# Starting credit for the two batch hand-back semaphores, `x2_ready` and `out_ready`, in the front and tail loops

A Trainium2 kernel in raw Bass, reviewed for correctness before it was run.

## The reference

~~~python
import numpy as np
import jax
import jax.numpy as jnp
def _softmax(x, axis=-1):
    return jax.nn.softmax(x, axis=axis)
def _gelu(x):
    return jax.nn.gelu(x, approximate=True)
def _silu(x):
    return jax.nn.silu(x)
def _sigmoid(x):
    return jax.nn.sigmoid(x)
def _layernorm(x, axis=-1, eps=1e-05):
    m = jnp.mean(x, axis=axis, keepdims=True)
    v = jnp.var(x, axis=axis, keepdims=True)
    return (x - m) / jnp.sqrt(v + eps)
def _scatter_add(tgt, idx, src, axis=0):
    return tgt.at[idx].add(src)
def _segment_sum(src, seg, n):
    return jax.ops.segment_sum(src, seg, n)
kernel_name = 'mk_adj_resnorm_d4_adj_r2_af9d91'
def setup_inputs(seed: int=0):
    np.random.seed(seed)
    _w = jnp.asarray
    def _rec_inputs():
        import jax
        import jax.numpy as jnp
        _gk = jax.random.key(seed)
        x = 7.22e-05 + 1 * jax.random.normal(jax.random.fold_in(_gk, 1), (64, 128, 128), jnp.float32)
        _a = jax.random.bernoulli(jax.random.fold_in(_gk, 2), 0.0625, (64, 128, 128))
        _a = jnp.logical_or(_a, jnp.swapaxes(_a, -1, -2))
        _a = jnp.logical_or(_a, jnp.eye(128, dtype=bool))
        _af = _a.astype(jnp.float32)
        _af = _af * jax.random.uniform(jax.random.fold_in(_gk, 3), (64, 128, 128), jnp.float32, 0.05, 1)
        adj = _af
        return (x, adj)
    x, adj = _rec_inputs()
    def _L0_gnn_setup():
        import jax, jax.numpy as jnp
        import numpy as np
        B, K, H = (32, 512, 128)
        LN_EPS = 1e-05
        def layer_norm(x, gamma, beta):
            mu = jnp.mean(x, axis=-1, keepdims=True)
            var = jnp.mean(jnp.square(x - mu), axis=-1, keepdims=True)
            return (x - mu) * jax.lax.rsqrt(var + LN_EPS) * gamma + beta
        key = jax.random.key(seed)
        k1, k2, k3, k4 = jax.random.split(key, 4)
        x = jax.random.normal(k1, (B, K, H), dtype=jnp.float32)
        adj = jax.random.uniform(k2, (B, K, K), dtype=jnp.float32)
        s = 1.0 / np.sqrt(H)
        W_rel = jax.random.normal(k3, (H, H), dtype=jnp.float32) * s
        b_rel = jnp.zeros((H,), dtype=jnp.float32)
        W_root = jax.random.normal(k4, (H, H), dtype=jnp.float32) * s
        ln_gamma = jnp.ones((H,), dtype=jnp.float32)
        ln_beta = jnp.zeros((H,), dtype=jnp.float32)
        return {'x': x, 'adj': adj, 'W_rel': W_rel, 'b_rel': b_rel, 'W_root': W_root, 'ln_gamma': ln_gamma, 'ln_beta': ln_beta}
    _L0_gnn_all = _L0_gnn_setup()
    _L0_gnn_in = {k: v for k, v in _L0_gnn_all.items() if k in ('W_rel', 'b_rel', 'W_root', 'ln_gamma', 'ln_beta')}
    del _L0_gnn_all
    def _L1_gnn_setup():
        import jax, jax.numpy as jnp
        import numpy as np
        from jax import lax
        DIM = 128
        EPS = 1e-05
        def _bn(h, g, b, m, v):
            scale = g / jnp.sqrt(v + EPS)
            return h * scale[None, :, None] + (b - m * scale)[None, :, None]
        def _conv1d(h, w, pad):
            return lax.conv_general_dilated(h, w, window_strides=(1,), padding=[(pad, pad)], dimension_numbers=('NCH', 'OIH', 'NCH'))
        key = jax.random.key(seed)
        ks = jax.random.split(key, 16)
        bs, n, d = (16, 1024, DIM)
        s = 0.05
        return {'x': jax.random.normal(ks[0], (bs, n, d), jnp.float32), 'mask': jnp.ones((bs, n, n), jnp.float32), 'w_se': jax.random.normal(ks[1], (3, d), jnp.float32) * s, 'b_se': jnp.zeros((3,), jnp.float32), 'conv1_w': jax.random.normal(ks[2], (d, d, 1), jnp.float32) * s, 'bn1_g': jnp.ones((d,), jnp.float32), 'bn1_b': jnp.zeros((d,), jnp.float32), 'bn1_m': jnp.zeros((d,), jnp.float32), 'bn1_v': jnp.ones((d,), jnp.float32), 'conv2_w': jax.random.normal(ks[3], (d, d, 17), jnp.float32) * s, 'bn2_g': jnp.ones((d,), jnp.float32), 'bn2_b': jnp.zeros((d,), jnp.float32), 'bn2_m': jnp.zeros((d,), jnp.float32), 'bn2_v': jnp.ones((d,), jnp.float32), 'w_msg': jax.random.normal(ks[4], (d, d), jnp.float32) * s, 'b_msg': jnp.zeros((d,), jnp.float32), 'w_ih': jax.random.normal(ks[5], (3 * d, 2 * d), jnp.float32) * s, 'b_ih': jnp.zeros((3 * d,), jnp.float32), 'w_hh': jax.random.normal(ks[6], (3 * d, d), jnp.float32) * s, 'b_hh': jnp.zeros((3 * d,), jnp.float32)}
    _L1_gnn_all = _L1_gnn_setup()
    _L1_gnn_in = {k: v for k, v in _L1_gnn_all.items() if k in ('w_se', 'b_se', 'conv1_w', 'bn1_g', 'bn1_b', 'bn1_m', 'bn1_v', 'conv2_w', 'bn2_g', 'bn2_b', 'bn2_m', 'bn2_v', 'w_msg', 'b_msg', 'w_ih', 'b_ih', 'w_hh', 'b_hh')}
    del _L1_gnn_all
    def _L2_gnn_setup():
        import jax, jax.numpy as jnp
        import numpy as np
        B, N, IN_DIM, HIDDEN, OUT_DIM = (32, 512, 128, 256, 128)
        key = jax.random.key(seed)
        k1, k2, k3, k4 = jax.random.split(key, 4)
        features = jax.random.normal(k1, (B, N, IN_DIM), dtype=jnp.float32)
        A = jax.random.uniform(k2, (B, N, N), dtype=jnp.float32)
        A = 0.5 * (A + jnp.swapaxes(A, -1, -2))
        lim0 = np.sqrt(6.0 / (IN_DIM + HIDDEN))
        lim1 = np.sqrt(6.0 / (HIDDEN + OUT_DIM))
        W0 = jax.random.uniform(k3, (HIDDEN, IN_DIM), minval=-lim0, maxval=lim0, dtype=jnp.float32)
        b0 = jnp.zeros((HIDDEN,), dtype=jnp.float32)
        W1 = jax.random.uniform(k4, (OUT_DIM, HIDDEN), minval=-lim1, maxval=lim1, dtype=jnp.float32)
        b1 = jnp.zeros((OUT_DIM,), dtype=jnp.float32)
        return {'features': features, 'A': A, 'W0': W0, 'b0': b0, 'W1': W1, 'b1': b1}
    _L2_gnn_all = _L2_gnn_setup()
    _L2_gnn_in = {k: v for k, v in _L2_gnn_all.items() if k in ('W0', 'b0', 'W1', 'b1')}
    del _L2_gnn_all
    def _L3_gnn_setup():
        import jax, jax.numpy as jnp
        import numpy as np
        D_IN = 128
        D_HID = 256
        key = jax.random.key(seed)
        k1, k2, k3, k4, k5, k6 = jax.random.split(key, 6)
        x = jax.random.normal(k1, (8, 2048, D_IN), dtype=jnp.float32)
        adj = jax.random.uniform(k2, (8, 2048, 2048), dtype=jnp.float32)
        s1 = 1.0 / np.sqrt(D_IN)
        s2 = 1.0 / np.sqrt(D_HID)
        W1 = jax.random.uniform(k3, (D_IN, D_HID), dtype=jnp.float32, minval=-s1, maxval=s1)
        b1 = jax.random.uniform(k4, (D_HID,), dtype=jnp.float32, minval=-s1, maxval=s1)
        W2 = jax.random.uniform(k5, (D_HID, D_IN), dtype=jnp.float32, minval=-s2, maxval=s2)
        b2 = jax.random.uniform(k6, (D_IN,), dtype=jnp.float32, minval=-s2, maxval=s2)
        eps = jnp.zeros((1,), dtype=jnp.float32)
        return {'x': x, 'adj': adj, 'eps': eps, 'W1': W1, 'b1': b1, 'W2': W2, 'b2': b2}
    _L3_gnn_all = _L3_gnn_setup()
    _L3_gnn_in = {k: v for k, v in _L3_gnn_all.items() if k in ('eps', 'W1', 'b1', 'W2', 'b2')}
    del _L3_gnn_all
    return {'x': x, 'adj': adj, 'L0_gnn_W_rel': _L0_gnn_in['W_rel'], 'L0_gnn_b_rel': _L0_gnn_in['b_rel'], 'L0_gnn_W_root': _L0_gnn_in['W_root'], 'L0_gnn_ln_gamma': _L0_gnn_in['ln_gamma'], 'L0_gnn_ln_beta': _L0_gnn_in['ln_beta'], 'L1_gnn_w_se': _L1_gnn_in['w_se'], 'L1_gnn_b_se': _L1_gnn_in['b_se'], 'L1_gnn_conv1_w': _L1_gnn_in['conv1_w'], 'L1_gnn_bn1_g': _L1_gnn_in['bn1_g'], 'L1_gnn_bn1_b': _L1_gnn_in['bn1_b'], 'L1_gnn_bn1_m': _L1_gnn_in['bn1_m'], 'L1_gnn_bn1_v': _L1_gnn_in['bn1_v'], 'L1_gnn_conv2_w': _L1_gnn_in['conv2_w'], 'L1_gnn_bn2_g': _L1_gnn_in['bn2_g'], 'L1_gnn_bn2_b': _L1_gnn_in['bn2_b'], 'L1_gnn_bn2_m': _L1_gnn_in['bn2_m'], 'L1_gnn_bn2_v': _L1_gnn_in['bn2_v'], 'L1_gnn_w_msg': _L1_gnn_in['w_msg'], 'L1_gnn_b_msg': _L1_gnn_in['b_msg'], 'L1_gnn_w_ih': _L1_gnn_in['w_ih'], 'L1_gnn_b_ih': _L1_gnn_in['b_ih'], 'L1_gnn_w_hh': _L1_gnn_in['w_hh'], 'L1_gnn_b_hh': _L1_gnn_in['b_hh'], 'L2_gnn_W0': _L2_gnn_in['W0'], 'L2_gnn_b0': _L2_gnn_in['b0'], 'L2_gnn_W1': _L2_gnn_in['W1'], 'L2_gnn_b1': _L2_gnn_in['b1'], 'L3_gnn_eps': _L3_gnn_in['eps'], 'L3_gnn_W1': _L3_gnn_in['W1'], 'L3_gnn_b1': _L3_gnn_in['b1'], 'L3_gnn_W2': _L3_gnn_in['W2'], 'L3_gnn_b2': _L3_gnn_in['b2']}
def reference(x, adj, L0_gnn_W_rel, L0_gnn_b_rel, L0_gnn_W_root, L0_gnn_ln_gamma, L0_gnn_ln_beta, L1_gnn_w_se, L1_gnn_b_se, L1_gnn_conv1_w, L1_gnn_bn1_g, L1_gnn_bn1_b, L1_gnn_bn1_m, L1_gnn_bn1_v, L1_gnn_conv2_w, L1_gnn_bn2_g, L1_gnn_bn2_b, L1_gnn_bn2_m, L1_gnn_bn2_v, L1_gnn_w_msg, L1_gnn_b_msg, L1_gnn_w_ih, L1_gnn_b_ih, L1_gnn_w_hh, L1_gnn_b_hh, L2_gnn_W0, L2_gnn_b0, L2_gnn_W1, L2_gnn_b1, L3_gnn_eps, L3_gnn_W1, L3_gnn_b1, L3_gnn_W2, L3_gnn_b2):
    import jax
    import jax.numpy as jnp
    def _L0_gnn_ref(x, adj, W_rel, b_rel, W_root, ln_gamma, ln_beta):
        import jax, jax.numpy as jnp
        import numpy as np
        B, K, H = (32, 512, 128)
        LN_EPS = 1e-05
        def layer_norm(x, gamma, beta):
            mu = jnp.mean(x, axis=-1, keepdims=True)
            var = jnp.mean(jnp.square(x - mu), axis=-1, keepdims=True)
            return (x - mu) * jax.lax.rsqrt(var + LN_EPS) * gamma + beta
        h = layer_norm(x, ln_gamma, ln_beta)
        agg = jnp.einsum('bij,bjh->bih', adj, h)
        conv = jnp.einsum('bkh,ho->bko', agg, W_rel) + b_rel + jnp.einsum('bkh,ho->bko', h, W_root)
        return x + jax.nn.relu(conv)
    def _L1_gnn_ref(x, mask, w_se, b_se, conv1_w, bn1_g, bn1_b, bn1_m, bn1_v, conv2_w, bn2_g, bn2_b, bn2_m, bn2_v, w_msg, b_msg, w_ih, b_ih, w_hh, b_hh):
        import jax, jax.numpy as jnp
        import numpy as np
        from jax import lax
        DIM = 128
        EPS = 1e-05
        def _bn(h, g, b, m, v):
            scale = g / jnp.sqrt(v + EPS)
            return h * scale[None, :, None] + (b - m * scale)[None, :, None]
        def _conv1d(h, w, pad):
            return lax.conv_general_dilated(h, w, window_strides=(1,), padding=[(pad, pad)], dimension_numbers=('NCH', 'OIH', 'NCH'))
        d = x.shape[-1]
        xc = jnp.transpose(x, (0, 2, 1))
        h = _bn(_conv1d(xc, conv1_w, 0), bn1_g, bn1_b, bn1_m, bn1_v)
        h = jax.nn.relu(h)
        h = _bn(_conv1d(h, conv2_w, 8), bn2_g, bn2_b, bn2_m, bn2_v)
        x_conv = jnp.transpose(jax.nn.relu(h + xc), (0, 2, 1))
        s = x @ w_se.T + b_se
        sq = jnp.sum(s * s, axis=-1)
        dist = sq[:, :, None] + sq[:, None, :] - 2.0 * jnp.einsum('bnd,bmd->bnm', s, s)
        A = jnp.exp(-dist) * mask
        msg = jax.nn.relu(x @ w_msg.T + b_msg)
        x_nmp = jnp.einsum('bnm,bmd->bnd', A, msg)
        x_in = jnp.concatenate([x_conv, x_nmp], axis=-1)
        gi = x_in @ w_ih.T + b_ih
        gh = x @ w_hh.T + b_hh
        gi_r, gi_z, gi_n = (gi[..., :d], gi[..., d:2 * d], gi[..., 2 * d:])
        gh_r, gh_z, gh_n = (gh[..., :d], gh[..., d:2 * d], gh[..., 2 * d:])
        r = jax.nn.sigmoid(gi_r + gh_r)
        z = jax.nn.sigmoid(gi_z + gh_z)
        nn_ = jnp.tanh(gi_n + r * gh_n)
        return (1.0 - z) * nn_ + z * x
    def _L2_gnn_ref(features, A, W0, b0, W1, b1):
        import jax, jax.numpy as jnp
        import numpy as np
        B, N, IN_DIM, HIDDEN, OUT_DIM = (32, 512, 128, 256, 128)
        deg = jnp.sum(A, axis=-1)
        d_isqrt = jax.lax.rsqrt(deg)
        n = A.shape[-1]
        Lap = deg[..., :, None] * jnp.eye(n, dtype=A.dtype) - A
        Lap_norm = d_isqrt[..., :, None] * Lap * d_isqrt[..., None, :]
        _, U = jnp.linalg.eigh(Lap_norm)
        agg = jnp.einsum('bmn,bmd->bnd', U, features)
        h = jax.nn.relu(jnp.einsum('bnd,hd->bnh', agg, W0) + b0)
        out = jnp.einsum('bnh,oh->bno', h, W1) + b1
        ret = jnp.einsum('bnm,bmo->bno', U, out)
        return ret
    def _L3_gnn_ref(x, adj, eps, W1, b1, W2, b2):
        import jax, jax.numpy as jnp
        import numpy as np
        D_IN = 128
        D_HID = 256
        aggregated = jnp.einsum('bnm,bmd->bnd', adj, x)
        h = (1.0 + eps) * x + aggregated
        h = jax.nn.relu(h @ W1 + b1)
        return h @ W2 + b2
    x = _layernorm(x + _L0_gnn_ref(x, adj, L0_gnn_W_rel, L0_gnn_b_rel, L0_gnn_W_root, L0_gnn_ln_gamma, L0_gnn_ln_beta), axis=-1)
    x = _layernorm(x + _L1_gnn_ref(x, adj, L1_gnn_w_se, L1_gnn_b_se, L1_gnn_conv1_w, L1_gnn_bn1_g, L1_gnn_bn1_b, L1_gnn_bn1_m, L1_gnn_bn1_v, L1_gnn_conv2_w, L1_gnn_bn2_g, L1_gnn_bn2_b, L1_gnn_bn2_m, L1_gnn_bn2_v, L1_gnn_w_msg, L1_gnn_b_msg, L1_gnn_w_ih, L1_gnn_b_ih, L1_gnn_w_hh, L1_gnn_b_hh), axis=-1)
    x = _layernorm(x + _L2_gnn_ref(x, adj, L2_gnn_W0, L2_gnn_b0, L2_gnn_W1, L2_gnn_b1), axis=-1)
    x = _layernorm(x + _L3_gnn_ref(x, adj, L3_gnn_eps, L3_gnn_W1, L3_gnn_b1, L3_gnn_W2, L3_gnn_b2), axis=-1)
    return x
_drawn_inputs = setup_inputs
def setup_inputs(seed=0):
    import zlib
    import numpy as np
    out = dict(_drawn_inputs(seed))
    spreads = {'L0_gnn_b_rel': (0.0, 0.1),
     'L0_gnn_ln_gamma': (1.0, 0.2),
     'L0_gnn_ln_beta': (0.0, 0.1),
     'L1_gnn_b_se': (0.0, 0.8),
     'L1_gnn_bn1_g': (1.0, 0.575),
     'L1_gnn_bn1_b': (0.0, 0.371),
     'L1_gnn_bn1_m': (0.0, 0.337),
     'L1_gnn_bn1_v': (1.0, 0.6),
     'L1_gnn_bn2_g': (1.0, 0.2),
     'L1_gnn_bn2_b': (0.0, 0.583),
     'L1_gnn_bn2_m': (0.0, 0.45),
     'L1_gnn_bn2_v': (1.0, 0.6),
     'L1_gnn_b_msg': (0.0, 0.1),
     'L1_gnn_b_ih': (0.0, 0.1),
     'L1_gnn_b_hh': (0.0, 0.306),
     'L2_gnn_b0': (0.0, 0.1),
     'L2_gnn_b1': (0.0, 0.1)}
    factors = {'L3_gnn_b1': 3.695}
    for name, (base, spread) in spreads.items():
        noise = np.random.default_rng([zlib.crc32(name.encode()), seed]).standard_normal(out[name].shape)
        drawn = base * np.exp(spread * noise) if base else spread * noise
        out[name] = jnp.asarray(drawn.astype(out[name].dtype))
    for name, factor in factors.items():
        out[name] = (out[name] * factor).astype(out[name].dtype)
    return out
~~~

## The kernel before

This version passed the check below.

Parts that the change does not touch are left out, as marked.

~~~python
from contextlib import ExitStack
import numpy as np
import concourse.bass as bass
from concourse import mybir
F32 = mybir.dt.float32
U32 = mybir.dt.uint32
ALU = mybir.AluOpType
ACT = mybir.ActivationFunctionType
X = mybir.AxisListType.X
B, N, D = 64, 128, 128
LEAF = 16
NL = N // LEAF
LQ = NL // 2
LEVELS = (32, 64, 128)
PANEL = 16
SWEEPS = 64
ROOT_ITERS = 10
GB = 16
EPS = 2.0 ** -24
ROWS = ("w_keep", "w_new", "e_keep", "e_new", "pole", "weight", "z")
PLANES = (["ident", "iota", "superdiag", "above"] + [f"block{s}" for s in LEVELS] + [f"outside{s}" for s in LEVELS]
          + [f"cut{s}" for s in LEVELS] + [f"upper{s}" for s in range(7)])
# ... lines 23 to 49 left out
def graph_net(nc, args, outs):
    ctx = ExitStack()
    with ctx:
        def sb(name, shape, dt=F32):
            return ctx.enter_context(nc.sbuf_tensor(name, shape, dt))
        def sem(name):
            return ctx.enter_context(nc.semaphore(name))
        def scratch(name, shape):
            return nc.dram_tensor(name, shape, F32, kind="Internal").ap()
# ... lines 59 to 69 left out
        psum = ctx.enter_context(nc.psum_tensor("psum", [128, 8, 512], F32))
# ... lines 71 to 126 left out
        A = args
# ... lines 128 to 141 left out
        def v_tridiagonal(v, st, lp):
# ... lines 143 to 208 left out
            st(v.tensor_copy(gvec[:, 5, :], tri[:, 1, :]))
            v.sem_inc(tri_ready, 1)
        def v_leaves(v, st, lp):
            v.wait_ge(lanes_in, 32)
# ... lines 213 to 260 left out
            with v.Fori(0, SWEEPS) as sw:
# ... lines 262 to 445 left out
                lp.rewind()
            v.sem_inc(leaves_ready, 1)
        def carve(big, at, width):
            return big[:, at:at + GB * width].rearrange("p (g n) -> p g n", g=GB)
# ... lines 450 to 456 left out
        def v_level_rows(v, st, lp, lev):
# ... lines 458 to 462 left out
            st(v.tensor_copy(g_z[:, :], psum[0:B, 1, 0:N]))
            v.sem_inc(S("to_graph_read"), 1)
            e_cut = gvec[:, 5, h - 1:N:blk]
            rho = gs[:, 22:22 + nb]
# ... lines 467 to 508 left out
            R = {n: blocks(g_rows[:, i, :]) for i, n in enumerate(ROWS)}
# ... lines 510 to 578 left out
            st(v.tensor_tensor(p_row, p_row, gvec[:, 0, :], ALU.add))
            v.sem_inc(S("rows_ready"), 1)
        NODE_COLS = (("rank", lambda: g_rank[:, :]), ("pole", lambda: g_rows[:, ROWS.index("pole"), :]),
                     ("weight", lambda: g_rows[:, ROWS.index("weight"), :]), ("on", lambda: g_onout[:, :]),
                     ("d", lambda: g_dall[:, :]))
        NBATCH = B // GB
        def v_level_merge(v, st, lp, lev):
# ... lines 586 to 589 left out
            for i in range(len(NODE_COLS)):
                st(v.tensor_copy(cols[:, i, :], psum[:, 2, i * B:(i + 1) * B]))
            v.sem_inc(S("to_node_read"), 1)
            allg = lambda ap: over(ap, GB, 1)
            perp = lambda ap: over(ap, N, 2)
# ... lines 595 to 597 left out
            with v.Fori(0, NBATCH) as i:
                cb = lambda n: col[n][:, bass.ds(i * GB, GB)]
                lp(v.tensor_tensor(perm, allg(pl["iota"]), perp(cb("rank")), ALU.is_equal))
                v.sem_inc(S("perm_ready"), 1)
                v.wait_ge(S("rows_in"), i * 16 + (16 * NBATCH * lev + 16))
                lp(v.tensor_tensor(m_t, new_r, allg(ident), ALU.mult))
# ... lines 604 to 607 left out
                lp(v.tensor_tensor(deflate, m_r, m_t, ALU.add))
                v.sem_inc(S("deflate_ready"), 1)
                lp(v.tensor_copy(on, cb("on")))
                lp(v.tensor_copy(own_w, cb("weight")))
# ... lines 612 to 710 left out
                lp(v.tensor_tensor(sec, m_t, m_r, ALU.add))
                v.sem_inc(S("sec_ready"), 1)
                lp(v.tensor_tensor(t0, org, eta, ALU.add))
                lp(v.tensor_tensor(t0, t0, on, ALU.mult))
# ... lines 715 to 719 left out
                lp.rewind()
                v.sem_inc(S("merged"), 1)
        FB = 4
        W4 = FB * N
# ... lines 724 to 744 left out
        par = sb("par", [D, 20])
        at = 0
        def wcut(width):
            nonlocal at
            at += width
            return wsb[:, at - width:at]
        w_rel, w_root, w_conv1, w_se, w_msg, w_ih, w_hh = (wcut(k) for k in (D, D, D, 4, D, 6 * D, 3 * D))
        w0T, w1T, w3a, w3b = (tail_w[:, k * 2 * D:(k + 1) * 2 * D] for k in range(4))
        (bn1s, bn1b, bn2s, bn2b, eps1) = (par[:, 13 + i:14 + i] for i in range(5))
        b_rel, b_se, b_msg, b_g, b_hh = (brow[:, a:b] for a, b in (
            (0, 128), (128, 132), (132, 260), (260, 772), (772, 1156)))
        b_o2, b_o3 = tail_b[:, 0:D], tail_b[:, D:2 * D]
        NF = B // FB
        def v_layernorm(v, lp, src, dst, nwait):
            mean, var, r = (ln_s[:, i, :] for i in range(3))
            wide = lambda ap: over(ap, N, 2)
            lp(v.tensor_reduce(mean, src, X, ALU.add))
            lp(v.tensor_scalar(mean, mean, 1.0 / D, None, ALU.mult))
            lp(v.tensor_tensor(xm, src, wide(mean), ALU.subtract))
            lp(v.tensor_tensor(sq4, xm, xm, ALU.mult))
            lp(v.tensor_reduce(var, sq4, X, ALU.add))
            v.tensor_scalar(r, var, 1.0 / D, 1e-5, ALU.mult, ALU.add).then_inc(S("ln_wanted"), 1)
            v.wait_ge(S("ln_ready"), nwait)
            lp(v.reciprocal(r, r))
            lp(v.tensor_tensor(dst, xm, wide(r), ALU.mult))
        PB = lambda b, n=N: psum[:, b, :].rearrange("p (g n) -> p g n", g=FB)
        def v_front(v, st, lp):
            v.wait_ge(consts_in, 32)
            v.wait_ge(S("weights_in"), WEIGHT_DMAS * 16)
            st(v.memset(ones[:, :], 1.0))
            st(v.memset(hp, 0.0))
            for k, (sc, bi) in enumerate(((bn1s, bn1b), (bn2s, bn2b))):
                g_, b_, m_, v_ = (par[:, 4 * k + n:4 * k + n + 1] for n in range(4))
                v.tensor_scalar(par[:, 18:19], v_, 1e-5, None, ALU.add).then_inc(S("ln_wanted"), 1)
                v.wait_ge(S("ln_ready"), k + 1)
                st(v.reciprocal(par[:, 18:19], par[:, 18:19]))
                st(v.tensor_tensor(sc, g_, par[:, 18:19], ALU.mult))
                st(v.tensor_tensor(bi, m_, sc, ALU.mult))
                st(v.tensor_tensor(bi, b_, bi, ALU.subtract))
            st(v.tensor_scalar(eps1, par[:, 12:13], 1.0, None, ALU.add))
            st(v.tensor_tensor(b_g[:, 0:256], b_g[:, 0:256], b_hh[:, 0:256], ALU.add))
            st(v.tensor_copy(b_g[:, 384:512], b_hh[:, 256:384]))
            v.sem_inc(S("front_ready"), 1)
            with v.Fori(0, NF) as i:
                v.wait_ge(S("x_in"), i * 32 + 32)
                v_layernorm(v, lp, xin, hn, i * 3 + 3)
                lp(v.tensor_tensor(hn, hn, over(lngb[:, 0, :], FB, 1), ALU.mult))
                lp(v.tensor_tensor(hn, hn, over(lngb[:, 1, :], FB, 1), ALU.add))
                v.sem_inc(S("h_ready"), 1)
                v.wait_ge(S("adjT_ps"), i + 1)
                v.tensor_copy(adjT, PB(1)).then_inc(S("adjT_ready"), 1)
                v.wait_ge(S("conv_ps"), i + 1)
                lp(v.scalar_tensor_tensor(flat(x1), psum[:, 3, :], 0.0, flat(xin), ALU.max, ALU.add))
                lp(v.tensor_tensor(x1, x1, xin, ALU.add))
                v_layernorm(v, lp, x1, x1, i * 3 + 4)
                v.sem_inc(S("x1_ready"), 1)
                v.wait_ge(S("s_ps"), i + 1)
                sp = psum[:, 7, 0:FB * 4].rearrange("p (g k) -> p g k", g=FB)
                lp(v.tensor_copy(au[:, :, 0:3], sp[:, :, 0:3]))
                lp(v.tensor_tensor(ln_s[:, 0:3, :].rearrange("p k g -> p g k"), au[:, :, 0:3], au[:, :, 0:3], ALU.mult))
                lp(v.tensor_reduce(au[:, :, 3], ln_s[:, 0:3, :].rearrange("p k g -> p g k"), X, ALU.add))
                lp(v.memset(au[:, :, 4:5], 1.0))
                lp(v.tensor_scalar(au2[:, :, 0:3], au[:, :, 0:3], 2.0, None, ALU.mult))
                lp(v.memset(au2[:, :, 3:4], -1.0))
                lp(v.tensor_scalar(au2[:, :, 4], au[:, :, 3], -1.0, None, ALU.mult))
                v.sem_inc(S("au_ready"), 1)
                v.wait_ge(S("au_ps"), i + 1)
                v.tensor_copy(au2T, psum[0:5, 1, :]).then_inc(S("au2T_ready"), 1)
                v.wait_ge(S("conv2_ps"), i + 1)
                lp(v.tensor_scalar(flat(xcT), psum[:, 6, :], bn2s, bn2b, ALU.mult, ALU.add))
                lp(v.tensor_tensor(xcT, xcT, x1T, ALU.add))
                v.tensor_scalar(xcT, xcT, 0.0, None, ALU.max).then_inc(S("xc_ready"), 1)
                v.wait_ge(S("e_ready"), i + 1)
                v.tensor_tensor(at4, e4, adjT, ALU.mult).then_inc(S("at_ready"), 1)
                v.wait_ge(S("rz_ready"), i + 1)
                lp(v.tensor_tensor(nn4, rz[:, :, 0:N], psum[:, 4:8, 3 * N:4 * N], ALU.mult))
                v.tensor_tensor(nn4, nn4, psum[:, 4:8, 2 * N:3 * N], ALU.add).then_inc(S("n_wanted"), 1)
                v.wait_ge(S("n_ready"), i + 1)
                lp(v.tensor_tensor(x2o, x1, nn4, ALU.subtract))
                lp(v.tensor_tensor(x2o, x2o, rz[:, :, N:2 * N], ALU.mult))
                lp(v.tensor_tensor(x2o, x2o, nn4, ALU.add))
                lp(v.tensor_tensor(x2o, x2o, x1, ALU.add))
                v_layernorm(v, lp, x2o, x2o, i * 3 + 5)
                v.sem_inc(S("x2_ready"), 1)
                lp.rewind()
        def a_front(a):
            for k in range(2):
                a.wait_ge(S("ln_wanted"), k + 1)
                a.activation(par[:, 18:19], par[:, 18:19], ACT.Sqrt).then_inc(S("ln_ready"), 1)
            with a.Fori(0, NF) as i:
                def root(k):
                    a.wait_ge(S("ln_wanted"), i * 3 + k)
                    a.activation(ln_s[:, 2, :], ln_s[:, 2, :], ACT.Sqrt).then_inc(S("ln_ready"), 1)
                root(3)
                a.wait_ge(S("hT_ps"), i + 1)
                a.copy(flat(hT), psum[:, 0, :]).then_inc(S("hT_ready"), 1)
                a.wait_ge(S("hw_ps"), i + 1)
                a.copy(flat(hw), psum[:, 2, :]).then_inc(S("hw_ready"), 1)
                root(4)
                a.wait_ge(S("x1T_ps"), i + 1)
                a.copy(flat(x1T), psum[:, 4, :]).then_inc(S("x1T_ready"), 1)
                a.wait_ge(S("conv1_ps"), i + 1)
                a.activation(hp[:, :, 8:8 + N], PB(5), ACT.Relu, bias=bn1b, scale=bn1s).then_inc(S("hp_ready"), 1)
                a.wait_ge(S("au_ps"), i + 1)
                a.copy(auT, psum[0:5, 0, :]).then_inc(S("auT_ready"), 1)
                a.wait_ge(S("dist_ps"), i + 1)
                a.activation(flat(e4), psum[:, 2, :], ACT.Exp).then_inc(S("e_ready"), 1)
                a.wait_ge(S("msg_ps"), i + 1)
                a.activation(flat(msg), psum[:, 3, :], ACT.Relu).then_inc(S("msg_ready"), 1)
                a.wait_ge(S("xn_ps"), i + 1)
                a.copy(flat(xnT), psum[:, 0, :]).then_inc(S("xn_ready"), 1)
                a.wait_ge(S("gates_ps"), i + 1)
                a.activation(rz, psum[:, 4:8, 0:2 * N], ACT.Sigmoid).then_inc(S("rz_ready"), 1)
                a.wait_ge(S("n_wanted"), i + 1)
                a.activation(nn4, nn4, ACT.Tanh).then_inc(S("n_ready"), 1)
                root(5)
        def transposes(t, bank, src, ready, parts=N):
            for g in range(FB):
                ins = t.transpose(psum[0:parts, bank, g * N:(g + 1) * N], src(g), ident)
            ins.then_inc(ready, 1)
        def pg(bank, g):
            return psum[:, bank, g * N:(g + 1) * N]
        def t_front(t):
            t.wait_ge(S("front_ready"), 1)
            with t.Fori(0, NF) as i:
                t.wait_ge(S("x_in"), i * 32 + 32)
                t.wait_ge(S("x2_ready"), i)
                transposes(t, 1, lambda g: adjb[:, g, :], S("adjT_ps"))
                t.wait_ge(S("h_ready"), i + 1)
                transposes(t, 0, lambda g: hn[:, g, :], S("hT_ps"))
                t.wait_ge(S("hT_ready"), i + 1)
                for g in range(FB):
                    ins = t.matmul(pg(2, g), hT[:, g, :], w_rel, start=True, stop=True)
                ins.then_inc(S("hw_ps"), 1)
                t.wait_ge(S("hw_ready"), i + 1)
                t.wait_ge(S("adjT_ready"), i + 1)
                for g in range(FB):
                    t.matmul(pg(3, g), adjT[:, g, :], hw[:, g, :], start=True, stop=False)
                    t.matmul(pg(3, g), hT[:, g, :], w_root, start=False, stop=False)
                    ins = t.matmul(pg(3, g), ones[:, :], b_rel, start=False, stop=True)
                ins.then_inc(S("conv_ps"), 1)
                t.wait_ge(S("x1_ready"), i + 1)
                transposes(t, 4, lambda g: x1[:, g, :], S("x1T_ps"))
                t.wait_ge(S("x1T_ready"), i + 1)
                for g in range(FB):
                    o = psum[:, 7, 4 * g:4 * g + 4]
                    t.matmul(o, x1T[:, g, :], w_se, start=True, stop=False)
                    ins = t.matmul(o, ones[:, :], b_se, start=False, stop=True)
                ins.then_inc(S("s_ps"), 1)
                t.matmul(psum[:, 5, :], w_conv1, flat(x1T), start=True, stop=True).then_inc(S("conv1_ps"), 1)
                t.wait_ge(S("au_ready"), i + 1)
                for bank, src in ((0, au), (1, au2)):
                    for g in range(FB):
                        ins = t.transpose(psum[0:5, bank, g * N:(g + 1) * N], src[:, g, 0:5], ident)
                ins.then_inc(S("au_ps"), 1)
                t.wait_ge(S("hp_ready"), i + 1)
                for k in range(17):
                    ins = t.matmul(psum[:, 6, :], conv2[:, k, :], hp[:, :, k:k + N], start=k == 0, stop=k == 16)
                ins.then_inc(S("conv2_ps"), 1)
                t.wait_ge(S("auT_ready"), i + 1)
                t.wait_ge(S("au2T_ready"), i + 1)
                for g in range(FB):
                    ins = t.matmul(pg(2, g), au2T[:, g * N:(g + 1) * N], auT[:, g * N:(g + 1) * N], start=True, stop=True)
                ins.then_inc(S("dist_ps"), 1)
                for g in range(FB):
                    t.matmul(pg(3, g), x1T[:, g, :], w_msg, start=True, stop=False)
                    ins = t.matmul(pg(3, g), ones[:, :], b_msg, start=False, stop=True)
                ins.then_inc(S("msg_ps"), 1)
                t.wait_ge(S("msg_ready"), i + 1)
                t.wait_ge(S("at_ready"), i + 1)
                for g in range(FB):
                    ins = t.matmul(pg(0, g), msg[:, g, :], at4[:, g, :], start=True, stop=True)
                ins.then_inc(S("xn_ps"), 1)
                t.wait_ge(S("xn_ready"), i + 1)
                t.wait_ge(S("xc_ready"), i + 1)
                for g in range(FB):
                    bank = psum[:, 4 + g, :]
                    wi = w_ih.rearrange("p (h n) -> p h n", h=2)
                    for a, b, terms in ((0, 256, 3), (256, 384, 2), (384, 512, 1)):
                        if terms >= 2:
                            t.matmul(bank[:, a:b], xcT[:, g, :], wi[:, 0, a:b], start=True, stop=False)
                            t.matmul(bank[:, a:b], xnT[:, g, :], wi[:, 1, a:b], start=False, stop=False)
                        if terms != 2:
                            wa = w_hh[:, a:b] if terms == 3 else w_hh[:, 256:384]
                            t.matmul(bank[:, a:b], x1T[:, g, :], wa, start=terms == 1, stop=False)
                        ins = t.matmul(bank[:, a:b], ones[:, :], b_g[:, a:b], start=False, stop=True)
                ins.then_inc(S("gates_ps"), 1)
        def v_tail(v, st, lp):
            with v.Fori(0, NF) as i:
                tk = over(tau_k[:, bass.ds(i * FB, FB)], N, 2)
                v.wait_ge(S("tail_in"), i * 48 + 48)
                v.tensor_tensor(vhT, vhT, over(pl["above"], FB, 1), ALU.mult).then_inc(S("vhT_ready"), 1)
                v.wait_ge(S("vh_ps"), i + 1)
                v.tensor_copy(flat(vh), psum[:, 0, :]).then_inc(S("vh_ready"), 1)
                lp(v.tensor_copy(flat(adjT), psum[:, 2, :]))
                lp(v.tensor_scalar(sq4[:, 0, :], ident, eps1, None, ALU.mult))
                lp(v.tensor_tensor(adjT, adjT, over(sq4[:, 0, :], FB, 1), ALU.add))
                lp(v.tensor_copy(ycur, over(ident, FB, 1)))
                lp(v.tensor_copy(yT, over(ident, FB, 1)))
                v.wait_ge(S("gram_ps"), i + 1)
                lp(v.tensor_tensor(nmat, PB(3), tk, ALU.mult))
                for s in range(7):
                    v.tensor_tensor(ns, nmat, over(pl[f"upper{s}"], FB, 1), ALU.mult).then_inc(S("ns_ready"), 1)
                    v.wait_ge(S("inv_ps"), i * 7 + (s + 1))
                    v.tensor_tensor(flat(ycur), flat(ycur), psum[:, 5, :], ALU.subtract).then_inc(S("y_ready"), 1)
                v.wait_ge(S("c_ps"), i + 1)
                v.tensor_tensor(ct, PB(0), tk, ALU.mult).then_inc(S("ct_ready"), 1)
                v.wait_ge(S("vc_ps"), i + 1)
                v.tensor_tensor(flat(u4), flat(ut), psum[:, 2, :], ALU.subtract).then_inc(S("u_ready"), 1)
                v.wait_ge(S("o_ps"), i + 1)
                v.tensor_copy(flat(o4), psum[:, 7, :]).then_inc(S("o_ready"), 1)
                v.wait_ge(S("ret_ps"), i + 1)
                lp(v.tensor_tensor(flat(x3), psum[:, 0, :], flat(xin), ALU.add))
                v_layernorm(v, lp, x3, x3, i * 2 + (3 * NF + 3))
                v.sem_inc(S("x3_ready"), 1)
                v.wait_ge(S("gin_ps"), i + 1)
                lp(v.tensor_tensor(flat(out4), psum[:, 4, :], flat(x3), ALU.add))
                v_layernorm(v, lp, out4, out4, i * 2 + (3 * NF + 4))
                v.sem_inc(S("out_ready"), 1)
                lp.rewind()
                v.wait_ge(S("out_stored"), i * 16 + 16)
        def a_tail(a):
            with a.Fori(0, NF) as i:
                def root(k):
                    a.wait_ge(S("ln_wanted"), i * 2 + (3 * NF + k))
                    a.activation(ln_s[:, 2, :], ln_s[:, 2, :], ACT.Sqrt).then_inc(S("ln_ready"), 1)
                a.wait_ge(S("out_ready"), i)
                a.copy(vts, vt[:, bass.ds(i * FB, FB), :]).then_inc(S("vts_ready"), 1)
                a.wait_ge(S("vh_ps"), i + 1)
                a.copy(flat(ut), psum[:, 1, :]).then_inc(S("ut_ready"), 1)
                for s in range(7):
                    a.wait_ge(S("ly_ps"), i * 7 + (s + 1))
                    a.copy(flat(mm4), psum[:, 4, :]).then_inc(S("ly_ready"), 1)
                    if s < 6:
                        a.wait_ge(S("yT_ps"), i * 6 + (s + 1))
                        a.copy(flat(yT), psum[:, 6, :]).then_inc(S("yT_ready"), 1)
                a.wait_ge(S("c2_ps"), i + 1)
                a.copy(flat(c2t), psum[:, 1, :]).then_inc(S("c2_ready"), 1)
                a.wait_ge(S("vf_ps"), i + 1)
                a.copy(flat(vf), psum[:, 3, :]).then_inc(S("vf_ready"), 1)
                a.wait_ge(S("aggT_ps"), i + 1)
                a.copy(flat(aggT), psum[:, 4, :]).then_inc(S("aggT_ready"), 1)
                a.wait_ge(S("hid_ps"), i + 1)
                a.activation(flat(hT0), psum[:, 5, :], ACT.Relu, bias=par[:, 8:9]).then_inc(S("hid_ready"), 1)
                a.activation(flat(hT1), psum[:, 6, :], ACT.Relu, bias=par[:, 9:10]).then_inc(S("hid_ready"), 1)
                root(3)
                a.wait_ge(S("h3_ps"), i + 1)
                a.copy(flat(hT3), psum[:, 1, :]).then_inc(S("h3_ready"), 1)
                a.wait_ge(S("hid3_ps"), i + 1)
                a.activation(flat(hT0), psum[:, 2, :], ACT.Relu, bias=par[:, 10:11]).then_inc(S("hid3_ready"), 1)
                a.activation(flat(hT1), psum[:, 3, :], ACT.Relu, bias=par[:, 11:12]).then_inc(S("hid3_ready"), 1)
                root(4)
        def t_tail(t):
            with t.Fori(0, NF) as i:
                t.wait_ge(S("out_ready"), i)
                t.wait_ge(S("tail_in"), i * 48 + 48)
                t.wait_ge(S("vts_ready"), i + 1)
                t.wait_ge(S("vhT_ready"), i + 1)
                for bank, src in ((0, vhT), (1, vts), (2, adjb)):
                    for g in range(FB):
                        ins = t.transpose(pg(bank, g), src[:, g, :], ident)
                ins.then_inc(S("vh_ps"), 1)
                t.wait_ge(S("vh_ready"), i + 1)
                for g in range(FB):
                    ins = t.matmul(pg(3, g), vh[:, g, :], vh[:, g, :], start=True, stop=True)
                ins.then_inc(S("gram_ps"), 1)
                for s in range(7):
                    t.wait_ge(S("ns_ready"), i * 7 + (s + 1))
                    if s:
                        t.wait_ge(S("yT_ready"), i * 6 + s)
                    for g in range(FB):
                        ins = t.matmul(pg(4, g), ns[:, g, :], ycur[:, g, :], start=True, stop=True)
                    ins.then_inc(S("ly_ps"), 1)
                    t.wait_ge(S("ly_ready"), i * 7 + (s + 1))
                    for g in range(FB):
                        ins = t.matmul(pg(5, g), yT[:, g, :], mm4[:, g, :], start=True, stop=True)
                    ins.then_inc(S("inv_ps"), 1)
                    t.wait_ge(S("y_ready"), i * 7 + (s + 1))
                    if s < 6:
                        transposes(t, 6, lambda g: ycur[:, g, :], S("yT_ps"))
                t.wait_ge(S("ut_ready"), i + 1)
                for g in range(FB):
                    ins = t.matmul(pg(0, g), vh[:, g, :], ut[:, g, :], start=True, stop=True)
                ins.then_inc(S("c_ps"), 1)
                t.wait_ge(S("ct_ready"), i + 1)
                for g in range(FB):
                    ins = t.matmul(pg(1, g), ycur[:, g, :], ct[:, g, :], start=True, stop=True)
                ins.then_inc(S("c2_ps"), 1)
                t.wait_ge(S("c2_ready"), i + 1)
                for g in range(FB):
                    ins = t.matmul(pg(2, g), vhT[:, g, :], c2t[:, g, :], start=True, stop=True)
                ins.then_inc(S("vc_ps"), 1)
                t.wait_ge(S("u_ready"), i + 1)
                transposes(t, 3, lambda g: u4[:, g, :], S("vf_ps"))
                for g in range(FB):
                    ins = t.matmul(pg(4, g), xin[:, g, :], u4[:, g, :], start=True, stop=True)
                ins.then_inc(S("aggT_ps"), 1)
                t.wait_ge(S("aggT_ready"), i + 1)
# ... lines 1043 to 1068 left out
        WEIGHT_DMAS = 24
        @block.vector
        def _(v):
            st, lp = Steps(v, vstep), Steps(v, vloop)
            v_front(v, st, lp)
            v.wait_ge(S("x2_stored"), 16 * NF)
            v.sem_inc(S("front_done"), 1)
            v_laplacian(v, st)
            v_tridiagonal(v, st, lp)
# ... lines 1078 to 1081 left out
            for b in range(NBATCH):
                bs = slice(b * GB, (b + 1) * GB)
                st(v.tensor_tensor(m_t, vt[:, bs, :], over(pl[f"cut{LEVELS[0]}"], GB, 1), ALU.mult))
                st(v.tensor_reduce(col["zn"][:, bs], m_t, X, ALU.add))
            v.sem_inc(S("merged"), 1)
            for lev in range(len(LEVELS)):
                v_level_rows(v, st, lp, lev)
                v_level_merge(v, st, lp, lev)
            v.sem_inc(S("eig_done"), 1)
            v_tail(v, st, lp)
        @block.scalar
# ... lines 1093 to 1157 left out
                        ins = t.matmul(bank(4, g), deflate[:, g, :], m_w[:, g, :], start=True, stop=True)
                    ins.then_inc(S("yv_ps"), 1)
                    t.wait_ge(S("yv_copied"), i + done)
                    t.wait_ge(S("sec_ready"), i + done)
                    for g in range(GB):
                        ins = t.transpose(bank(0, g), sec[:, g, :], ident)
                    ins.then_inc(S("sec_ps"), 1)
                    t.wait_ge(S("secT_copied"), i + done)
                    for g in range(GB):
                        ins = t.matmul(bank(4, g), m_w[:, g, :], m_y[:, g, :], start=True, stop=True)
                    ins.then_inc(S("vn_ps"), 1)
                    t.wait_ge(S("merged"), i + (NBATCH * lev + 2))
            t_tail(t)
        @block.gpsimd
        def _(p):
            p.wait_ge(S("front_done"), 1)
            p.memset(vt[:, :, :], 0.0).then_inc(vt_cleared, 1)
        @block.sync
        def _(sy):
            sy.dma_start(plane[:, :, :], A["planes"]).then_inc(consts_in, 16)
            sy.dma_start(leafc[:, :], A["leaf_consts"]).then_inc(consts_in, 16)
            loads = [(w_rel, A["L0_gnn_W_rel"]), (w_root, A["L0_gnn_W_root"]), (w_conv1, A["conv1T"]),
                     (w_se, A["w_seT"]), (w_msg, A["w_msgT"]),
                     (w_ih.rearrange("p (h n) -> p h n", h=2), A["w_ihT"].rearrange("(h p) n -> p h n", h=2)),
                     (w_hh, A["w_hhT"]), (w0T, A["W0T"]),
                     (w1T.rearrange("p (h n) -> p h n", h=2), A["W1T"].rearrange("(h p) n -> p h n", h=2)),
                     (w3a, A["L3_gnn_W1"]),
                     (w3b.rearrange("p (h n) -> p h n", h=2), A["L3_gnn_W2"].rearrange("(h p) n -> p h n", h=2)),
                     (conv2, A["conv2T"]), (par[:, 0:12], A["columns"]),
                     (par[:, 12:13], A["L3_gnn_eps"].rearrange("(a b) -> a b", a=1).broadcast_to([D, 1])),
                     (lngb[:, 0, :], A["L0_gnn_ln_gamma"].rearrange("(a b) -> a b", a=1).broadcast_to([N, D])),
                     (lngb[:, 1, :], A["L0_gnn_ln_beta"].rearrange("(a b) -> a b", a=1).broadcast_to([N, D]))]
            r1 = lambda n: A[n].rearrange("(a b) -> a b", a=1)
            loads += [(b_rel, r1("L0_gnn_b_rel")), (b_se, A["b_se4"]), (b_msg, r1("L1_gnn_b_msg")),
                      (b_g[:, 0:384], r1("L1_gnn_b_ih")), (b_hh, r1("L1_gnn_b_hh")),
                      (b_o2, r1("L2_gnn_b1")), (b_o3, r1("L3_gnn_b2")), (b_g[:, 384:512], r1("L0_gnn_b_rel"))]
            assert len(loads) == WEIGHT_DMAS
            for dst, src in loads:
                sy.dma_start(dst, src).then_inc(S("weights_in"), 16)
            xd, ad = A["x"].rearrange("g n c -> n g c"), A["adj"].rearrange("g n c -> n g c")
            x2d = x2_dram.rearrange("g n c -> n g c")
            sy.wait_ge(S("front_ready"), 1)
            with sy.Fori(0, NF) as i:
                sy.wait_ge(S("x2_ready"), i)
                sy.dma_start(xin, xd[:, bass.ds(i * FB, FB), :]).then_inc(S("x_in"), 16)
                sy.dma_start(adjb, ad[:, bass.ds(i * FB, FB), :]).then_inc(S("x_in"), 16)
                sy.wait_ge(S("x2_ready"), i + 1)
                sy.dma_start(x2d[:, bass.ds(i * FB, FB), :], x2o).then_inc(S("x2_stored"), 16)
            sy.wait_ge(S("x2_stored"), NF * 16)
            sy.wait_ge(S("front_done"), 1)
            sy.dma_start(big_b[0:B, :], A["adj"].rearrange("g i j -> g (i j)")).then_inc(adj_g_in, 16)
            sy.wait_ge(tri_ready, 1)
            sy.dma_start(reflector_dram.rearrange("g i j -> g (i j)"), big_a[0:B, :]).then_inc(tri_stored, 16)
            sy.dma_start(tri_dram.rearrange("a g n -> g a n"), tri[:, :, :]).then_inc(tri_stored, 16)
            sy.wait_ge(tri_stored, 32)
            lanes = tri_dram.rearrange("a g (h w) -> a (g h) w", h=2)
            for a in range(2):
                sy.dma_start(l_tri[:, a].rearrange("p q i -> p (q i)"), lanes[a]).then_inc(lanes_in, 16)
            sy.wait_ge(leaves_ready, 1)
            sy.dma_start(leaf_d_dram.rearrange("g (h w) -> (g h) w", h=2), l_arr[:, 0].rearrange("p q i -> p (q i)"))\
                .then_inc(leaves_stored, 16)
            sy.dma_start(leaf_v_dram.rearrange("g (h q) c r -> (g h) (q c r)", h=2),
                         l_z[:].rearrange("p q c r -> p (q c r)")).then_inc(leaves_stored, 16)
            sy.wait_ge(leaves_stored, 32)
            sy.wait_ge(vt_cleared, 1)
            for b in range(NL):
                rr = slice(b * LEAF, (b + 1) * LEAF)
                sy.dma_start(vt[rr, :, rr], leaf_v_dram[:, b].rearrange("g c r -> c g r")).then_inc(leaves_in, 16)
            sy.dma_start(col["dn"], leaf_d_dram.rearrange("g n -> n g"), allow_slow_non_contiguous=True).then_inc(leaves_in, 16)
            for lev in range(len(LEVELS)):
                sy.wait_ge(S("rows_ready"), lev + 1)
                sy.dma_start(rows_dram, g_rows[:, :, :].rearrange("g r n -> g (r n)")).then_inc(S("rows_stored"), 16)
                sy.wait_ge(S("rows_stored"), lev * 16 + 16)
                with sy.Fori(0, NBATCH) as i:
                    sy.wait_ge(S("merged"), i + (NBATCH * lev + 1))
                    sy.dma_start(rowsb.rearrange("p g r n -> p g (r n)"),
                                 rows_dram[bass.ds(i * GB, GB), :].unsqueeze(0).broadcast_to([N, GB, len(ROWS) * N]))\
                        .then_inc(S("rows_in"), 16)
            sy.wait_ge(S("eig_done"), 1)
            with sy.Fori(0, NF) as i:
                sy.wait_ge(S("out_ready"), i)
                sy.dma_start(xin, x2d[:, bass.ds(i * FB, FB), :]).then_inc(S("tail_in"), 16)
                sy.dma_start(adjb, ad[:, bass.ds(i * FB, FB), :]).then_inc(S("tail_in"), 16)
                sy.dma_start(vhT, reflector_dram.rearrange("g k n -> k g n")[:, bass.ds(i * FB, FB), :]).then_inc(S("tail_in"), 16)
                sy.wait_ge(S("out_ready"), i + 1)
                sy.dma_start(outs["out"].rearrange("g n c -> n g c")[:, bass.ds(i * FB, FB), :], out4).then_inc(S("out_stored"), 16)
            sy.wait_ge(S("out_stored"), NF * 16)
def layouts(i):
    c = np.ascontiguousarray
    a = {n: c(i[n]) for n in ("x", "adj", "L0_gnn_W_rel", "L0_gnn_W_root", "L0_gnn_b_rel", "L0_gnn_ln_gamma",
                              "L0_gnn_ln_beta", "L1_gnn_b_msg", "L1_gnn_b_ih", "L1_gnn_b_hh", "L2_gnn_b1",
                              "L3_gnn_eps", "L3_gnn_W1", "L3_gnn_W2", "L3_gnn_b2")}
    a["conv1T"] = c(np.asarray(i["L1_gnn_conv1_w"])[:, :, 0].T)
    a["conv2T"] = c(np.asarray(i["L1_gnn_conv2_w"]).transpose(1, 2, 0))
    a["w_seT"] = c(np.pad(np.asarray(i["L1_gnn_w_se"]).T, ((0, 0), (0, 1))))
    a["b_se4"] = c(np.pad(np.asarray(i["L1_gnn_b_se"])[None, :], ((0, 0), (0, 1))))
    a["w_msgT"] = c(np.asarray(i["L1_gnn_w_msg"]).T)
    a["w_ihT"] = c(np.asarray(i["L1_gnn_w_ih"]).T)
    a["w_hhT"] = c(np.asarray(i["L1_gnn_w_hh"]).T)
    a["W0T"] = c(np.asarray(i["L2_gnn_W0"]).T)
    a["W1T"] = c(np.asarray(i["L2_gnn_W1"]).T)
    halves = [np.asarray(i[n]).reshape(2, D) for n in ("L2_gnn_b0", "L3_gnn_b1")]
    a["columns"] = c(np.stack([np.asarray(i[f"L1_gnn_bn{k}_{n}"]) for k in (1, 2) for n in "gbmv"]
                              + [h[k] for h in halves for k in range(2)], 1))
    a["planes"] = planes()
    a["leaf_consts"] = leaf_consts()
    return a
def kernel(**inputs):
    from concourse import bacc as _bacc
    from concourse.bass_utils import run_bass_kernel_spmd as _run
    nc = _bacc.Bacc("TRN2", target_bir_lowering=False, num_devices=1)
    arrays = layouts(inputs)
    args = {n: nc.dram_tensor(n, a.shape, mybir.dt.from_np(a.dtype), kind="ExternalInput").ap() for n, a in arrays.items()}
    out = nc.dram_tensor("out", (B, N, D), F32, kind="ExternalOutput").ap()
    graph_net(nc, args, {"out": out})
    return _run(nc, [arrays], core_ids=[0]).results[0]["out"]
~~~

## The change

The loops that walk the 64 graphs in sixteen batches hand their buffers back through `x2_ready` (front) and `out_ready` (tail). The change has the vector engine post one increment on each before its loop starts, so the first trip waits for a real signal and not for the value zero. Every wait on the two semaphores in the tensor, scalar and sync loops moves up by one to match. The order of work in later trips is meant to stay as it was.

~~~diff
--- before.py
+++ after.py
@@ -784,8 +784,9 @@
             st(v.tensor_scalar(eps1, par[:, 12:13], 1.0, None, ALU.add))
             st(v.tensor_tensor(b_g[:, 0:256], b_g[:, 0:256], b_hh[:, 0:256], ALU.add))
             st(v.tensor_copy(b_g[:, 384:512], b_hh[:, 256:384]))
             v.sem_inc(S("front_ready"), 1)
+            v.sem_inc(S("x2_ready"), 1)
             with v.Fori(0, NF) as i:
                 v.wait_ge(S("x_in"), i * 32 + 32)
                 v_layernorm(v, lp, xin, hn, i * 3 + 3)
                 lp(v.tensor_tensor(hn, hn, over(lngb[:, 0, :], FB, 1), ALU.mult))
@@ -867,9 +868,9 @@
         def t_front(t):
             t.wait_ge(S("front_ready"), 1)
             with t.Fori(0, NF) as i:
                 t.wait_ge(S("x_in"), i * 32 + 32)
-                t.wait_ge(S("x2_ready"), i)
+                t.wait_ge(S("x2_ready"), i + 1)
                 transposes(t, 1, lambda g: adjb[:, g, :], S("adjT_ps"))
                 t.wait_ge(S("h_ready"), i + 1)
                 transposes(t, 0, lambda g: hn[:, g, :], S("hT_ps"))
                 t.wait_ge(S("hT_ready"), i + 1)
@@ -929,8 +930,9 @@
                             t.matmul(bank[:, a:b], x1T[:, g, :], wa, start=terms == 1, stop=False)
                         ins = t.matmul(bank[:, a:b], ones[:, :], b_g[:, a:b], start=False, stop=True)
                 ins.then_inc(S("gates_ps"), 1)
         def v_tail(v, st, lp):
+            v.sem_inc(S("out_ready"), 1)
             with v.Fori(0, NF) as i:
                 tk = over(tau_k[:, bass.ds(i * FB, FB)], N, 2)
                 v.wait_ge(S("tail_in"), i * 48 + 48)
                 v.tensor_tensor(vhT, vhT, over(pl["above"], FB, 1), ALU.mult).then_inc(S("vhT_ready"), 1)
@@ -967,9 +969,9 @@
             with a.Fori(0, NF) as i:
                 def root(k):
                     a.wait_ge(S("ln_wanted"), i * 2 + (3 * NF + k))
                     a.activation(ln_s[:, 2, :], ln_s[:, 2, :], ACT.Sqrt).then_inc(S("ln_ready"), 1)
-                a.wait_ge(S("out_ready"), i)
+                a.wait_ge(S("out_ready"), i + 1)
                 a.copy(vts, vt[:, bass.ds(i * FB, FB), :]).then_inc(S("vts_ready"), 1)
                 a.wait_ge(S("vh_ps"), i + 1)
                 a.copy(flat(ut), psum[:, 1, :]).then_inc(S("ut_ready"), 1)
                 for s in range(7):
@@ -995,9 +997,9 @@
                 a.activation(flat(hT1), psum[:, 3, :], ACT.Relu, bias=par[:, 11:12]).then_inc(S("hid3_ready"), 1)
                 root(4)
         def t_tail(t):
             with t.Fori(0, NF) as i:
-                t.wait_ge(S("out_ready"), i)
+                t.wait_ge(S("out_ready"), i + 1)
                 t.wait_ge(S("tail_in"), i * 48 + 48)
                 t.wait_ge(S("vts_ready"), i + 1)
                 t.wait_ge(S("vhT_ready"), i + 1)
                 for bank, src in ((0, vhT), (1, vts), (2, adjb)):
@@ -1197,12 +1199,12 @@
             xd, ad = A["x"].rearrange("g n c -> n g c"), A["adj"].rearrange("g n c -> n g c")
             x2d = x2_dram.rearrange("g n c -> n g c")
             sy.wait_ge(S("front_ready"), 1)
             with sy.Fori(0, NF) as i:
-                sy.wait_ge(S("x2_ready"), i)
+                sy.wait_ge(S("x2_ready"), i + 1)
                 sy.dma_start(xin, xd[:, bass.ds(i * FB, FB), :]).then_inc(S("x_in"), 16)
                 sy.dma_start(adjb, ad[:, bass.ds(i * FB, FB), :]).then_inc(S("x_in"), 16)
-                sy.wait_ge(S("x2_ready"), i + 1)
+                sy.wait_ge(S("x2_ready"), i + 2)
                 sy.dma_start(x2d[:, bass.ds(i * FB, FB), :], x2o).then_inc(S("x2_stored"), 16)
             sy.wait_ge(S("x2_stored"), NF * 16)
             sy.wait_ge(S("front_done"), 1)
             sy.dma_start(big_b[0:B, :], A["adj"].rearrange("g i j -> g (i j)")).then_inc(adj_g_in, 16)
@@ -1234,13 +1236,13 @@
                                  rows_dram[bass.ds(i * GB, GB), :].unsqueeze(0).broadcast_to([N, GB, len(ROWS) * N]))\
                         .then_inc(S("rows_in"), 16)
             sy.wait_ge(S("eig_done"), 1)
             with sy.Fori(0, NF) as i:
-                sy.wait_ge(S("out_ready"), i)
+                sy.wait_ge(S("out_ready"), i + 1)
                 sy.dma_start(xin, x2d[:, bass.ds(i * FB, FB), :]).then_inc(S("tail_in"), 16)
                 sy.dma_start(adjb, ad[:, bass.ds(i * FB, FB), :]).then_inc(S("tail_in"), 16)
                 sy.dma_start(vhT, reflector_dram.rearrange("g k n -> k g n")[:, bass.ds(i * FB, FB), :]).then_inc(S("tail_in"), 16)
-                sy.wait_ge(S("out_ready"), i + 1)
+                sy.wait_ge(S("out_ready"), i + 2)
                 sy.dma_start(outs["out"].rearrange("g n c -> n g c")[:, bass.ds(i * FB, FB), :], out4).then_inc(S("out_stored"), 16)
             sy.wait_ge(S("out_stored"), NF * 16)
 def layouts(i):
     c = np.ascontiguousarray
~~~

## The check

The check is the build for the chip, then a run in the instruction-level simulator with its race detector on. The run must end, and the outputs must be finite and agree with the reference within bounds. The ways it can end:

A. it passes
B. a data race: two accesses to the same memory (SBUF, PSUM or DRAM) that nothing orders, a PSUM bank conflict among them
C. a semaphore race: a wait that different increments can meet, or an increment or clear that is not ordered with a wait and can change what the wait sees
D. deadlock or hang: instructions wait on each other for ever, whether the build finds the cycle, the simulator stops, or the run times out
E. NaN or inf turns up in an output or on the way
F. wrong values: finite, but they differ from the reference by more than the check allows
G. a read of memory that was never written or still holds another tile's data, or an access out of bounds
H. the build refuses the kernel: no space, an operand or instruction that the hardware rules do not allow, or a check of the builder such as low-precision accumulation
I. the chip stops the program with an error

## The review, before the run

**Values, front loop.** `NF` is 64 / 4 = 16. Only the vector engine increments `x2_ready`: once before the loop and once at the end of each trip, so the total is 17. Before trip i ends the value is at most i+1; after it, i+2.
- Sync load: `sy.wait_ge(S("x2_ready"), i + 1)` at trip 0 needs 1, which is the credit. At trip i it needs the end of vector trip i-1, exactly what `i` meant before.
- Sync store of `x2o`: `i + 2` needs 2 at trip 0, so the credit alone cannot release it. Trip 15 needs 17, which is reached.
- Tensor: `t.wait_ge(S("x2_ready"), i + 1)` guards the first transposes into bank 1 against the previous trip. It still means vector trip i-1 is done, and its largest need is 16.

**Values, tail loop.** `out_ready` gets the credit as the first line of `v_tail`, then one increment per trip, again 17.
- `a_tail`, `t_tail` and the sync loads wait for `i + 1`.
- The sync store of `out4` waits for `i + 2`, at most 17.

All six shown waits moved, and both stores got the larger step. A store left at `i + 1` would have read `x2o` or `out4` early, but neither was left.

**Deadlock, front.** The vector engine posts `front_ready` and then the credit before its first `v.wait_ge(S("x_in"), i * 32 + 32)`. Sync waits for `front_ready`, then for the credit, then issues the loads. Nothing that precedes the credit depends on a load of the loop.

**Deadlock, tail.** The vector engine posts `eig_done` and then the credit, and only then waits for `tail_in`. Sync needs both before loading. Scalar and tensor now also hold at trip 0 until the vector engine enters `v_tail`. By then the vector engine has finished every level merge, so it needs nothing from `a_tail` or `t_tail` to get there. The trip ends with `v.wait_ge(S("out_stored"), i * 16 + 16)`. The store behind it needs i+2, posted just before that wait, so there is no cycle.

**Semaphore race.** Each semaphore has one incrementing engine, in program order. Value k therefore always names the same event, and neither semaphore is cleared in the shown code.

**What a bare `sem_inc` proves.** The Trainium skill's PSUM page says an increment on a sequencer instruction is no completion signal for engine work before it. The two credits are such increments, but no new data dependency rests on them. `b_g`, `ones` and `hp` are covered by the unchanged `front_ready`. The trip-0 read `a.copy(vts, vt[:, ...])` was ordered in the passing version with a wait for zero, so a later start only tightens it. The per-trip increments follow `lp(...)` steps as before.

**Buffers used again.**
- `xin` and `adjb` are reloaded only after the vector engine ended the previous trip, as before.
- `x2o` is stored without a per-trip wait on `x2_stored`. The next trip rewrites it behind loads issued after that store on the same engine. This weak spot already existed; its order of instructions is unchanged and it passed.
- `out4` is protected by `out_stored`.
- PSUM bank use is untouched.

**Build and numerics.** `i + 2` is the same kind of wait expression as `i + (NBATCH * lev + 2)`. No arithmetic, shape or allocation changes, and no new semaphore name appears.

**Least trusted place.** The omitted ranges, the rest of `t_tail` and the middle of the scalar and tensor blocks, could hold another wait on one of the two semaphores. It would then be one increment too weak. The rest of `t_tail` computes up to `gin_ps`, before the vector engine posts `out_ready`, so it has no reason to wait on it. The level work in the tensor block is paced by `merged` in what is shown of it.

Chances: A 95%, B 2%, C 1%, D 1%, E 0.2%, F 0.3%, G 0.2%, H 0.2%, I 0.1%.

Forecast: A.

## The result

The version passed the check.

## Which parts matter

Each of these was run through the same check:

- the change without its part at lines 933 to 971 (from `with v.Fori(0, NF) as i:`) of the kernel before: deadlocked ("DeadlockException: Deadlock detected! / simulate(): machine quiescent with 7 timeline(s) still parked — deadlock: /   core 0 I-3501: parked on SemWait { wait: SyncWait { sync_type: semaphore, id: 150, ant_name: Some("tail_in"), wait_mode: sem_ge_reg, wait_value: None, wait_reg: Some("DVE_tmp_3498") }, receive_overhead_ns: 7 }")
- the change without its part at lines 1201 to 1204 (from `sy.wait_ge(S("x2_ready"), i)`) of the kernel before: read memory that it had not written, or went out of bounds ("RuntimeError: Attempt to read data for sbuf tensor big_a (id: 7) accessed memory that's uninitialized")
- the change without its part at lines 1238 to 1242 (from `sy.wait_ge(S("out_ready"), i)`) of the kernel before: failed with a data race ("RaceCondition: Single-core race (core 0) / WRITE(big_a) without proper synchronization with prior op WRITE(big_a) that updates tail_in to 16, but this WRITE only waited on tail_in >= 0. Both are SDMA packets (numbered per (queue, engine) ring, over the whole run, in the order their producers registered them): prior is packets on HWDGE queue of SP (qSPDynamicHW) engines 0,1,2,3,4,5,6,7,8,9,10,11,12,13,14,15 (#105 on engine 0); current is packets on HWDGE queue of SP (qSPDynamicHW) engines 0,1,2,3,4,5,6,7,8,9,10,11,12,13,14,15 (#109 on engine 0): same ring")

## Why

The change raises the whole scale of two counters by one. It holds because each counter has one incrementing engine in the code shown, and because every shown wait moved with the credit.

**Counts.** The vector engine posts `x2_ready` once before its loop and once at the end of each of 16 trips, 17 in all. Value i+1 means "trip i-1 ended", with the credit standing for trip -1, and value i+2 means "trip i ended". `out_ready` has the same scale.
- Loads wait for `i + 1` and stores for `i + 2`.
- The highest need is 17, at trip 15, and it is reached.

**Loads before the first trip, tail.** On the vector engine, `v.sem_inc(S("out_ready"), 1)` stands before the loop. Inside the loop come `v.wait_ge(S("tail_in"), i * 48 + 48)` and, near the trip's end, the next increment. On sync, `sy.wait_ge(S("out_ready"), i + 1)` stands before the three loads that raise `tail_in`.
- One run left out the credit together with the scalar wait's move. Sync then needs 1 at trip 0, which only the end of the vector trip posts.
- The vector engine needs 48 from loads that sync has not issued. The run deadlocked, and the printed message shows a wait on `tail_in` parked.

The front loop has the same shape: without its credit, sync would wait for 1 and the vector engine for `x_in` at 32. This was not run.

**The front store.** `sy.wait_ge(S("x2_ready"), i + 2)` orders the read of `x2o` behind the end of the same vector trip. With the sync part left out, the store waits for `i + 1`, which is 1 at trip 0. The credit meets that before the vector engine has computed `x2o`. The run stopped on an uninitialised read of `big_a`. That `x2o` lies in `big_a` is inferred from this message, because its allocation is left out above.

**The tail loads.** With the sync tail part left out, the credit meets both the store's 1 at trip 0 and the load's 1 at trip 1. Neither waits for vector trip 0.
- The reported race is a write to `big_a` against the write that takes `tail_in` to 16, the first load of trip 0.
- The later write "only waited on tail_in >= 0". The loads never wait on `tail_in` themselves. In the full change the order passes through the vector engine: it waits for 48 and later posts the second `out_ready`. The credit carries no such history.
- The race was reported on a load, so this run does not show the early read of `out4` as a separate fault.

**The tensor waits.** `t.wait_ge(S("x_in"), i * 32 + 32)` can be met only after sync has issued both loads of trip i, and those stand behind `x2_ready` at i+1. `tail_in` does the same for `t_tail`. By the code, the tensor engine's own waits are thus implied, and leaving them unmoved would probably have done no harm. Not run.

**The scalar wait.** `a.wait_ge(S("out_ready"), i + 1)` has no load semaphore in front of it in the trip. Its move was left out only together with the credit, so no run shows whether it matters alone.

The runs do not settle whether the left-out lines hold another wait on these names. The pass only shows that none broke the simulated run.

## On a chip

The credits are bare increments, and the Trainium skill's page on PSUM says an increment on a sequencer instruction does not prove that earlier engine work has finished; by the code, sync's first loads already stand behind `front_ready` or `eig_done`, posted by the same engine in the same way. In the front loop `x2o` is rewritten without a per-trip wait on `x2_stored`, so it relies on how the store and the next trip's loads complete on the DMA queues. The change leaves that as it was, and no chip run is shown.

## The review in hindsight

The forecast was right. The deciding step was to assign a meaning to each value: "the credit alone cannot release it" for the front store, and value k "always names the same event" because one engine increments in program order. It also foresaw that a store left at `i + 1` would read early, and the run without the front sync part bears that out. The deadlock section named the tail chain that the run without the credit then closed.

One slip did not affect the result. "All six shown waits moved" is a miscount: there are seven, three on `x2_ready` (tensor, sync load, sync store) and four on `out_ready` (scalar, tensor, sync load, sync store). The phrase "both stores got the larger step" holds for the value they wait for, `i + 2`; the move itself was one for every wait. For the tail the review named only the early store; it did not say that with both sync waits unmoved the loads of trip 1 could overwrite trip 0's buffers, which fits the race the run reported. By the code, an unmoved load wait alone would not allow this, because the moved store wait of trip 0 stands before the loads of trip 1 on the same engine; this was not run.

## What to carry to other kernels

When a starting increment is added to a semaphore, list every wait on that name on every engine and write down which event each value now means. A credit without the moved waits can let a store or a reload pass one trip early; moved waits without the credit can close a cycle at trip 0. Check loads and stores separately, which the runs here did not do; they gave an uninitialised read for unmoved front waits, a race between writes for unmoved tail waits, and a deadlock for a missing tail credit.
